# A change to a kernel

A Trainium2 kernel in raw Bass. Each change is traced through the code before it is run; then its result is given, and at the end why.

## The inputs

From the reference program:

~~~python
kernel_name = 'mk_cond_seq_d1_seqx_r4_e9ce3f'
~~~

The reference program's inputs, by name, type and shape:

~~~text
x: float32 [2, 1024, 288]
cond_1152: float32 [2, 288]
L0_cond_w_adaln: float32 [288, 1728]
L0_cond_b_adaln: float32 [1728]
L0_cond_w_qkv: float32 [288, 864]
L0_cond_b_qkv: float32 [864]
L0_cond_w_proj: float32 [288, 288]
L0_cond_b_proj: float32 [288]
L0_cond_w_gate: float32 [288, 4]
L0_cond_w1: float32 [4, 288, 1152]
L0_cond_b1: float32 [4, 1152]
L0_cond_w2: float32 [4, 1152, 288]
L0_cond_b2: float32 [4, 288]
~~~

## The kernel

This version passes the check below. Parts that the changes do not touch are left out, as marked.

~~~python
import math
from contextlib import ExitStack
import concourse.bass as bass
from concourse import mybir
ALU = mybir.AluOpType
ACT = mybir.ActivationFunctionType
AX = mybir.AxisListType
F32 = mybir.dt.float32
F32R = mybir.dt.float32r
F16 = mybir.dt.float16
I32 = mybir.dt.int32
U32 = mybir.dt.uint32
P = 128
B, N, C = 2, 1024, 288
T = B * N
NT = T // P
NH, HD = 16, 18
HP = 32
HA = HD + 1
GH = 4
NG = NH // GH
GG = B * NG
GC = GH * HD
HALF = N // 2
KT = N // P
QT = HALF // P
# ... lines 27 to 37 left out
BIAS_AT = 3 * HP
REM = C - 2 * P
LN_EPS = 1e-6
SCALE = HD ** -0.5
SH_MSA, SC_MSA = 0, C
G_MSA, SH_MLP, SC_MLP = 0, C, 2 * C
PRODUCTS = [(0, 0, 0, 0), (0, 1, 0, 1), (0, 2, 0, 2), (0, 0, 1, 0), (0, 1, 1, 1), (1, 0, 0, 0), (1, 1, 0, 1)]
def f32(ap):
    return ap.bitcast(F32)
def split_weights(eng, hi, lo, raw, done):
# ... lines 48 to 51 left out
    for i, q in enumerate((1, 3)):
        s = slice(q * HP, q * HP + REM)
# ... lines 54 to 56 left out
def load_rows(eng, dst, w, sem):
    eng.dma_start(dst[:, 0:2], w[0:2 * P].rearrange("(k p) n -> p k n", p=P)).then_inc(sem, 16)
    for q in range(4):
        eng.dma_start(dst[q * HP:q * HP + REM, 2], w[2 * P:C]).then_inc(sem, 16)
LOADS = 5
def rounds(*stages, extra=None):
    for r in range(min(0, *(d for d, _ in stages)), NT + max(d for d, _ in stages)):
# ... lines 64 to 68 left out
def build_kernel(nc, x, cond, w_adaln, b_adaln, w_qkv, b_qkv, w_proj, b_proj, w_gate, w1, b1, w2, b2, out):
    outer = ExitStack()
    def sb(stack, name, shape, dt=F32):
        return stack.enter_context(nc.sbuf_tensor(name, shape, dt))
    def far(stack, name, shape, dt=F32):
        return stack.enter_context(nc.sbuf_tensor(name, shape, dt, side="right"))
    def pb(stack, name, shape, dt=F32):
        return stack.enter_context(nc.psum_tensor(name, shape, dt))
    def sem(stack, name):
        return stack.enter_context(nc.semaphore(name))
    o_dram = nc.dram_tensor("o_scratch", (B, 2, P, QT, C), F32, kind="Internal").ap()
# ... lines 80 to 82 left out
    with outer:
# ... lines 84 to 92 left out
        xn_dram = nc.dram_tensor("xn_scratch", (P, NT, WIDE_ROW), F32, kind="Internal").ap()
# ... lines 94 to 99 left out
        with before_experts:
# ... lines 101 to 103 left out
            with setup_and_attention:
                v_aug = sb(setup_and_attention, "v_aug", [P, NT, NH, HA])
                wqk = (sb(setup_and_attention, "wqk_raw", [P, 3, 2, GC]),
                       sb(setup_and_attention, "wqk_hi", [P, 3, 2, GH, HP], F32R),
                       sb(setup_and_attention, "wqk_lo", [P, 2, 2, GH, HP], F32R),
                       sb(setup_and_attention, "bqk", [P, GG, 2]),
                       sem(setup_and_attention, "w_ld"), sem(setup_and_attention, "w_split"),
                       sem(setup_and_attention, "bias_ld"))
                heads = HeadParts(nc, sb, sem, setup_and_attention, x_hi, x_lo, wqk)
                late.stage_in(heads.parts)
                setup(nc, sb, pb, sem, xt, cond, w_adaln, b_adaln, w_qkv, b_qkv, x_hi, x_lo, mod_late, g_mlp, ident,
                      half_neg, v_aug, wqk, heads, outputs_in.tiles)
                late.projection_weights(far, before_experts)
                attention(nc, sb, pb, sem, w_qkv, ident, v_aug, wqk, heads, o_dram, late, outputs_in, mod_late)
# ... lines 118 to 120 left out
class OutputTiles:
# ... lines 122 to 127 left out
    def load(self, sp, t):
        b, half, qt = t // KT, (t % KT) // QT, t % QT
# ... lines 130 to 137 left out
class LateWeights:
# ... lines 139 to 141 left out
    def __init__(self, nc, sem, outer, w_proj, b_proj, w_gate, w1, b1, w2, b2):
# ... lines 143 to 146 left out
        self.tails = nc.dram_tensor("w1_tails", (NE, P, H), F32, kind="Internal").ap()
# ... lines 148 to 161 left out
    def projection_weights(self, far, stack):
        self.wp_hi = [far(stack, f"wp_hi{b}", [P, 3, C], F32R) for b in range(B)]
        self.wp_lo = [far(stack, f"wp_lo{b}", [P, 2, C], F32R) for b in range(B)]
        self.wg = far(stack, "wg", [P, 3, HP])
        self.bp_raw = far(stack, "bp_raw", [2 * HP, C])
        self.bp_g = far(stack, "bp_g", [2 * HP, B, C])
        self.bp = far(stack, "bp", [2 * HP, B, C], F32R)
        self.ones = far(stack, "ones", [2 * HP, P], F32R)
    def add_place(self, flat):
        self.places.append((split_tiles(flat, 3, 2, H, 0), split_tiles(flat, HT, HT, C, 5 * H)))
    def tail_buffers(self, sb, stack):
# ... lines 173 to 175 left out
        self.eb_raw = sb(stack, "eb_raw", [NE * HT, P + HP])
        self.eb_hi = sb(stack, "eb_hi", [NE * HT, P + HP], F32R)
        self.eb_lo = sb(stack, "eb_lo", [NE * HT, P + HP])
    def stage_in(self, parts):
        words = f32(parts[:].rearrange("p a b n -> p (a b n)"))
# ... lines 181 to 186 left out
    def load_tails(self, eng):
        last = self.w1[:, 2 * P:C].rearrange("e r n -> r e n")
        for q in (0, 2, 3):
            eng.dma_start(self.tails[:, q * HP:(q + 1) * HP].rearrange("e r n -> r e n"), last).then_inc(self.tail_ld, 16)
        eng.dma_start(self.eb_raw[:, 0:P], self.b1.rearrange("e (a n) -> (e a) n", n=P)).then_inc(self.eb_ld, 16)
        eng.dma_start(self.eb_raw[:, P:P + HP], self.b2.rearrange("e (a n) -> (e a) n", n=HP)).then_inc(self.eb_ld, 16)
# ... lines 193 to 197 left out
    def store_expert_biases(self, eng):
        eng.wait_ge(self.tail_ld, 48)
        eng.wait_ge(self.eb_ok, 2)
        for e in range(NE):
            s = slice(e * HT, (e + 1) * HT)
            for i, part in enumerate((f32(self.eb_hi[s]), self.eb_lo[s])):
                eng.dma_start(self.tails[e, BIAS_AT + i].rearrange("(a n) -> a n", n=P), part[:, 0:P])\
                   .then_inc(self.tail_st, 16)
                eng.dma_start(self.tails[e, BIAS_AT + 2 + i, 0:C].rearrange("(a n) -> a n", n=HP), part[:, P:P + HP])\
                   .then_inc(self.tail_st, 16)
    def load_tail_chunk(self, eng, i):
        c = slice(i * C, (i + 1) * C)
# ... lines 210 to 220 left out
    def store_tail_chunk(self, eng, i):
        c = slice(i * C, (i + 1) * C)
        eng.wait_ge(self.tl_ok, 2 * (i + 1))
        for e in range(NE):
            eng.dma_start(self.tails[e, HP:2 * HP, c], self.tl_lo[e * REM:(e + 1) * REM]).then_inc(self.tail_st, 16)
    def load_projections(self, eng):
        eng.wait_ge(self.bp_zero, 2)
        for q in range(2):
            eng.dma_start(self.bp_raw[q * HP:q * HP + 1], self.b_proj.rearrange("(a n) -> a n", a=1))\
# ... lines 230 to 237 left out
    def split_projections(self, eng, gate):
        eng.memset(f32(self.ones[:]), 1.0).then_inc(self.bp_ok, 1)
        eng.wait_ge(self.bp_ld, 32)
        eng.tensor_tensor(self.bp_g[:], self.bp_raw[:].unsqueeze(1).broadcast_to([2 * HP, B, C]), gate[0:2 * HP],
# ... lines 242 to 245 left out
        eng.tensor_tensor(self.bp[HP:HP + 1], self.bp_g[HP:HP + 1], f32(self.bp[HP:HP + 1]), ALU.subtract)\
# ... lines 247 to 256 left out
    def load_piece(self, eng, e, i):
# ... lines 258 to 261 left out
        if i < 3:
            c = slice(i * self.PIECE, (i + 1) * self.PIECE)
# ... lines 264 to 268 left out
        else:
            r = slice((i - 3) * self.PIECE, (i - 2) * self.PIECE)
            eng.dma_start(buf[:, :, 0:C], self.w2[e, r].rearrange("(k p) n -> p k n", p=P))\
               .then_inc(self.piece_ld[i % 2], 16)
    def piece(self, e, i):
        (w1s, w2s), raw = self.places[e], self.raw(e, i)
        if i < 3:
            c = slice(i * self.PIECE, (i + 1) * self.PIECE)
            hi, lo = (w[:, :, c] for w in w1s)
        else:
            r = slice(3 * (i - 3), 3 * (i - 2))
# ... lines 280 to 284 left out
    def piece_high(self, act, e, i):
        raw, hi, _ = self.piece(e, i)
# ... lines 287 to 293 left out
    def split_piece(self, pool, e, i):
        raw, hi, _ = self.piece(e, i)
# ... lines 296 to 298 left out
def load_group_weights(sp, w_qkv, wqk_raw, w_ld, g):
# ... lines 300 to 303 left out
    for q in range(4):
        sp.dma_start(wqk_raw[q * HP:q * HP + REM, 2], w_qkv[2 * P:C, 0:2 * C]
                     .rearrange("p (a n) -> p a n", a=2)[:, :, c:c + GC]).then_inc(w_ld, 16)
def split_group_weights(eng, wqk, g):
    wqk_raw, wqk_hi, wqk_lo, _, w_ld, w_split, _ = wqk
    eng.wait_ge(w_ld, 16 * 6 * (g + 1))
    hi = wqk_hi[:, :, :, :, 0:HD].rearrange("p k a h d -> p (k a) h d")
    lo = wqk_lo[:, :, :, :, 0:HD].rearrange("p k a h d -> p (k a) h d")
    raw = wqk_raw[:].rearrange("p k a (h d) -> p (k a) h d", d=HD)
# ... lines 313 to 315 left out
    for i, q in enumerate((1, 3)):
        r = slice(q * HP, q * HP + REM)
# ... lines 318 to 320 left out
class HeadParts:
    Q_LO, Q_HI, K_HI, K_LO = range(4)
    BLOCK = 64
    MAX_ROW = 3 * HD
    STACKS = 3
    def __init__(self, nc, sb, sem, stack, x_hi, x_lo, wqk):
        self.nc, self.x, self.wqk = nc, (x_hi, x_lo), wqk
        self.parts = sb(stack, "parts", [P, 4, 2, HALF], F32R)
        self.proj_f = sb(stack, "proj_f", [P, 2, HALF])
        self.stacks = [sb(stack, f"stack{i}", [P, 2, 2, 2, HALF], F32R) for i in range(2)]
        self.proj_mm = sem(stack, "proj_mm")
        self.proj_ok = sem(stack, "proj_ok")
        self.parts_ok = sem(stack, "parts_ok")
        self.ones_ok = sem(stack, "stack_ones_ok")
        self.stack_ld = [sem(stack, f"stack_ld{h}") for h in range(GH)]
    def parts_count(self, g, u):
        return 4 if g == 0 else 4 + 8 * (g - 1) + 2 * (u + 1)
    def ones_rows(self, pool, i):
        for hh in range(2):
            s = slice(hh * self.BLOCK + HP, (hh + 1) * self.BLOCK)
            pool.memset(f32(self.stacks[i][s, :, 1]), 1.0).then_inc(self.ones_ok, 1)
            pool.wait_ge(self.ones_ok, 2 * i + hh + 1)
    def products(self, g, a, half, bank, some=slice(0, len(PRODUCTS))):
        nc, tok = self.nc, (g // NG) * N + half * HALF
        for i, (xs, xk, ws, wk) in list(enumerate(PRODUCTS))[some]:
            w = self.wqk[1 + ws][:, wk, a].rearrange("p h d -> p (h d)")
            mm = nc.tensor.matmul(bank, w, self.x[xs][:, xk, tok:tok + HALF], start=(i == 0), stop=(i == 6))
        return mm
    def multiply(self, g, u, bank):
        self.products(g, u % 2, u // 2, bank[:]).then_inc(self.proj_mm, 1)
    def high(self, act, g, u, bank):
        half, a = u // 2, u % 2
        act.wait_ge(self.proj_mm, 4 * g + u + 1)
        self.nc.scalar.activation(self.parts[:, (self.Q_HI, self.K_HI)[a], half], bank[:], ACT.Identity,
                                  bias=self.wqk[3][:, g, a:a + 1])
    def whole(self, act, g, u, bank):
        n, a = 4 * g + u, u % 2
        if n >= 2:
            act.wait_ge(self.parts_ok, n - 1)
        self.nc.scalar.activation(self.proj_f[:, u % 2], bank[:], ACT.Identity, bias=self.wqk[3][:, g, a:a + 1])\
            .then_inc(self.proj_ok, 1)
    def low(self, pool, g, u):
        half, a = u // 2, u % 2
# ... lines 364 to 378 stand in the diff
    ctx = ExitStack()
    KC, KN = 96, 3
    wqk_raw, wqk_hi, wqk_lo, bqk, w_ld, w_split, bias_ld = wqk
    with ctx:
        mod_early = sb(ctx, "mod_early", [P, B, 2 * C])
        x_in = sb(ctx, "x_in", [P, NT, C])
        cond_t = sb(ctx, "cond_t", [KC, KN, B])
        sig = sb(ctx, "sig", [KC, KN, B])
        silu = sb(ctx, "silu", [KC, KN, B])
        silu_b = sb(ctx, "silu_b", [KC + 1, KN, B, P])
        wa = sb(ctx, "wa", [KC + 1, KN, MOD])
        bv = sb(ctx, "bv", [P, C])
        wv_raw = sb(ctx, "wv_raw", [P, 3, C])
        wv_hi = sb(ctx, "wv_hi", [P, 3, C], F32R)
        wv_lo = sb(ctx, "wv_lo", [P, 2, C], F32R)
        stats = sb(ctx, "stats", [P, NT, 6])
        mv = sb(ctx, "mv", [P, NT, 2])
        veps = sb(ctx, "veps", [P, NT])
        rstd = sb(ctx, "rstd", [P, NT])
        shift = sb(ctx, "shift", [P, NT])
        xn = sb(ctx, "xn", [P, 2, C])
        xm = sb(ctx, "xm", [P, 2, C])
        mod_ps = [pb(ctx, f"mod_ps{i}", [P, 512]) for i in range(3)]
        t_ps = [pb(ctx, f"t_ps{i}", [P, 3, P]) for i in range(3)]
        v_ps = [pb(ctx, f"v_ps{i}", [P, 512]) for i in range(2)]
# ... lines 404 to 430 left out
        v_ok = sem(ctx, "v_ok")
        MOD_BLOCKS = [(b, j) for b in range(B) for j in (1, 0)] + [(b, j) for b in range(B) for j in range(2, 6)]
        EARLY = 2 * C
        UNITS_AT = (9, 11, 13, 15)
        block = ctx.enter_context(nc.Block())
        @block.sync
        def _(sp):
            for b in range(B):
                sp.dma_start(cond_t[:, :, b], cond[b].rearrange("(k p) -> p k", p=KC)).then_inc(cond_ld, 16)
            for part, cols in enumerate((slice(0, EARLY), slice(EARLY, MOD))):
                sp.dma_start(wa[0:KC, :, cols], w_adaln[:, cols].rearrange("(k p) n -> p k n", p=KC))\
                  .then_inc(wa_ld[part], 16)
                sp.dma_start(wa[KC:KC + 1, KN - 1, cols], b_adaln[cols].rearrange("(a n) -> a n", a=1))\
                  .then_inc(wa_ld[part], 16)
                if part == 0:
                    for i in range(0, NT, 4):
                        sp.dma_start(x_in[:, i:i + 4], xt[:, i:i + 4]).then_inc(x_ld[i // 4], 16)
            load_group_weights(sp, w_qkv, wqk_raw, w_ld, 0)
            sp.wait_ge(bias_zero, 2)
            for h in range(GH):
                for a in range(2):
                    for b in range(B):
                        sp.dma_start(bqk[h * HP:h * HP + HD, b * NG:(b + 1) * NG, a],
                                     b_qkv[a * C:(a + 1) * C].rearrange("(g h d) -> h d g", h=GH, d=HD)[h])\
# ... lines 455 to 461 stand in the diff
            nc.gpsimd.memset(half_neg[:], -0.5).then_inc(const_ok, 1)
            pool.wait_ge(const_ok, 2)
            nc.gpsimd.affine_select(out=ident[:], in_=ident[:], compare_op=ALU.not_equal, fill=1.0, base=0,
                                    pattern=[[-1, P]], channel_multiplier=1).then_inc(const_ok, 1)
            pool.wait_ge(wv_ld, 16 * LOADS)
            split_weights(pool, wv_hi[:], wv_lo[:], wv_raw[:], (wv_ok, 0))
            nc.gpsimd.memset(bqk[:, :, 0], 0.0).then_inc(bias_zero, 1)
            nc.gpsimd.memset(bqk[:, :, 1], 1.0).then_inc(bias_zero, 1)
            nc.gpsimd.memset(f32(wqk_hi[:]), 0.0).then_inc(bias_zero, 1)
            nc.gpsimd.memset(f32(wqk_lo[:]), 0.0).then_inc(bias_zero, 1)
            pool.wait_ge(bias_zero, 4)
            for i in range(2):
                heads.ones_rows(pool, i)
            def roots(b):
                s = slice(b * KT, (b + 1) * KT)
                pool.wait_ge(veps_ok, b + 1)
                nc.gpsimd.tensor_tensor(rstd[:, s], veps[:, s], half_neg[:, s], ALU.pow).then_inc(rstd_ok, 1)
            roots(0)
            def add_shift(t):
                pool.wait_ge(xm_ok, t + 1)
                if t >= 4:
                    pool.wait_ge(t_ok, t - 3)
                nc.gpsimd.tensor_tensor(h[:, t % 4, 0:C], xm[:, t % 2], mod_early[:, t // KT, SH_MSA:SH_MSA + C],
                                        ALU.add).then_inc(h_ok, 1)
            def first_group(r):
# ... lines 487 to 491 left out
                if r - 2 in UNITS_AT:
                    heads.low(pool, 0, UNITS_AT.index(r - 2))
            rounds((2, add_shift), extra=first_group)
        @block.scalar
        def _(act):
            load_rows(act, wv_raw, w_qkv[:, 2 * C:3 * C], wv_ld)
            act.dma_start(bv[:], b_qkv[2 * C:3 * C].rearrange("(a n) -> a n", a=1).broadcast_to([P, C]))\
               .then_inc(bv_ld, 16)
            act.wait_ge(cond_ld, 32)
            nc.scalar.activation(sig[:], cond_t[:], ACT.Exp, scale=-1.0).then_inc(exp_ok, 1)
            def normalise(t):
                act.wait_ge(shift_ok, 2 * (t // KT) + 2)
                if t >= 2:
                    act.wait_ge(xm_ok, t - 1)
                nc.scalar.activation(xn[:, t % 2], x_in[:, t], ACT.Identity, scale=rstd[:, t:t + 1],
                                     bias=shift[:, t:t + 1]).then_inc(xn_ok, 1)
            def remainder(t):
                act.wait_ge(h_ok, t + 1)
                rem = h[:, t % 4, 2 * P:C].unsqueeze(1).broadcast_to([P, 3, REM])
                nc.scalar.copy(h[:, t % 4, C:3 * P].rearrange("p (q c) -> p q c", q=3), rem).then_inc(rem_ok, 1)
            def high_part(t):
                act.wait_ge(t_ok, t + 1)
                nc.scalar.copy(x_hi[:, :, t * P:(t + 1) * P], t_ps[t % 3][:]).then_inc(hi_ok, 1)
            def first_group(r):
                if r - 1 in UNITS_AT:
                    u = UNITS_AT.index(r - 1)
                    if u == 0:
                        act.wait_ge(bias_ld, 16 * 16)
# ... lines 520 to 525 stand in the diff
            nc.vector.memset(v_aug[:, :, :, HD:HA], 1.0)
            dve.wait_ge(exp_ok, 1)
            nc.vector.tensor_scalar(sig[:], sig[:], 1.0, None, ALU.add).then_inc(silu_step, 1)
            dve.wait_ge(silu_step, 1)
            nc.vector.reciprocal(sig[:], sig[:]).then_inc(silu_step, 1)
            dve.wait_ge(silu_step, 2)
            nc.vector.tensor_tensor(silu[:], cond_t[:], sig[:], ALU.mult).then_inc(silu_step, 1)
            dve.wait_ge(silu_step, 3)
            for k in range(KN):
                nc.vector.tensor_copy(silu_b[0:KC, k], silu[:, k].unsqueeze(2).broadcast_to([KC, B, P]))\
                  .then_inc(silu_ok, 1)
            def tile_stats(t):
                dve.wait_ge(x_ld[t // 4], 16)
                nc.vector.bn_stats(stats[:, t], x_in[:, t]).then_inc(stat_ok, 1)
            def tile_moments(t):
                dve.wait_ge(stat_ok, t + 1)
                nc.vector.bn_aggr(mv[:, t], stats[:, t]).then_inc(mv_ok, 1)
            def variances(b):
                s = slice(b * KT, (b + 1) * KT)
                dve.wait_ge(mv_ok, (b + 1) * KT)
                nc.vector.tensor_scalar(veps[:, s], mv[:, s, 1], LN_EPS, None, ALU.add).then_inc(veps_ok, 1)
            def shifts(b):
                s = slice(b * KT, (b + 1) * KT)
                dve.wait_ge(rstd_ok, b + 1)
                nc.vector.tensor_tensor(shift[:, s], mv[:, s, 0], rstd[:, s], ALU.mult).then_inc(shift_ok, 1)
# ... lines 551 to 575 left out
            def low_parts(t):
                s = slice(t * P, (t + 1) * P)
                dve.wait_ge(hi_ok, t + 1)
                nc.vector.tensor_tensor(x_lo[:, :, s], t_ps[t % 3][:, 0:2], f32(x_hi[:, 0:2, s]), ALU.subtract)
                nc.vector.tensor_tensor(x_hi[2 * HP:P, 2, s], t_ps[t % 3][2 * HP:P, 2], f32(x_hi[2 * HP:P, 2, s]),
                                        ALU.subtract).then_inc(lo_ok, 1)
            def values(t):
                dve.wait_ge(v_mm, t + 1)
                nc.vector.tensor_tensor(v_aug[:, t, :, 0:HD], v_ps[t % 2][:, 0:C].rearrange("p (h d) -> p h d", d=HD),
                                        bv[:].rearrange("p (h d) -> p h d", d=HD), ALU.add).then_inc(v_ok, 1)
# ... lines 586 to 599 left out
        def _(pe):
            def modulation(i):
# ... lines 602 to 606 left out
                for k in range(KN):
                    rows = slice(0, KC + (k == KN - 1))
                    mm = nc.tensor.matmul(mod_ps[i % 3][:, 0:C], silu_b[rows, k, b], wa[rows, k, j * C:(j + 1) * C],
# ... lines 610 to 623 left out
            def values(t):
# ... lines 625 to 627 left out
                for i, (xs, xk, ws, wk) in enumerate(PRODUCTS):
# ... lines 629 to 631 left out
            def beside(r):
                if 2 * B + r < len(MOD_BLOCKS):
                    modulation(2 * B + r)
                if r in UNITS_AT:
# ... lines 636 to 639 left out
                    if u >= 2:
                        pe.wait_ge(heads.proj_ok, u - 1)
                    pe.wait_ge(lo_ok, QT * (u // 2 + 1))
                    heads.multiply(0, u, mod_ps[u % 2])
            rounds((11, values), (4, transposes), extra=beside)
STEPS = 2 * KT
PAIRS = GH // 2
BLOCKS = 2 * GH * QT
# ... lines 648 to 651 left out
PROJ_AT = (1, 4, 7, 10)
UNITS = len(PROJ_AT)
def score_item(g, st, h):
    before = sum(GH * STEPS + UNITS * (i + 2 < GG) for i in range(g))
    return UNITS + before + GH * st + h + sum(st > at for at in PROJ_AT if g + 2 < GG)
def proj_item(g, u):
    return u if g == 1 else score_item(g - 2, PROJ_AT[u], GH - 1) + 1
class MaxPlan:
    def __init__(self):
        self.lead, self.steps, self.last = [], [[] for _ in range(STEPS * GG)], []
        self.rows_at, self.out_at, self.count, self.block = {}, {}, 0, 0
        self.maxima(self.lead, BLOCKS)
        self.turn(self.lead, "rows", 0)
        self.maxima(self.lead, AHEAD)
        due = []
        for t, items in enumerate(self.steps):
# ... lines 668 to 670 left out
            for turn in due:
                self.turn(items, "rows", turn)
# ... lines 673 to 678 left out
        self.turn(self.last, "out", 2 * GG - 1)
    def maxima(self, items, upto):
        while self.block < min(upto, 2 * GG * BLOCKS):
            n = PAIR_BLOCKS
            if self.block + n > upto:
                break
            items.append((self.count, "max", self.block // BLOCKS, self.block % BLOCKS, n))
            self.block, self.count = self.block + n, self.count + 1
    def turn(self, items, kind, turn):
        (self.rows_at if kind == "rows" else self.out_at)[turn] = self.count
        items.append((self.count, kind, turn, 0, 0))
        self.count += 1
def attention(nc, sb, pb, sem, w_qkv, ident, v_aug, wqk, heads, o_dram, late, outputs_in, mod_late):
    ctx = ExitStack()
    with ctx:
        wqk_raw, _, _, _, w_ld, w_split, _ = wqk
        proj_mm, parts_ok, stack_ld = heads.proj_mm, heads.parts_ok, heads.stack_ld
        heads.stacks.append(sb(ctx, "stack2", [P, 2, 2, 2, HALF], F32R))
        stack = heads.stacks
        negmax = sb(ctx, "negmax", [P, 2, BLOCKS])
        rowmax = sb(ctx, "rowmax", [P, 2, GH * QT])
        rows_hi = sb(ctx, "rows_hi", [GH * QT, 2, P], F32R)
        rows_lo = sb(ctx, "rows_lo", [GH * QT, 2, P], F32R)
        probs = sb(ctx, "probs", [P, 2, GH, HALF])
# ... lines 703 to 709 stand in the diff
        o_ps = pb(ctx, "o_ps", [P, HALF])
        zero_ok = sem(ctx, "zero_ok")
        max_mm = sem(ctx, "max_mm")
        max_free = sem(ctx, "max_free")
# ... lines 714 to 720 stand in the diff
        o_evac = sem(ctx, "o_evac")
        rsum_ok = sem(ctx, "rsum_ok")
        out_st = outputs_in.stored
        plan = MaxPlan()
        def max_bank(n):
            return m_ps[n % 2][:, 0]
        block = ctx.enter_context(nc.Block())
        @block.sync
        def _(sp):
            def load_w(g):
                if g < GG:
                    sp.wait_ge(w_split, 4 * g)
                    load_group_weights(sp, w_qkv, wqk_raw, w_ld, g)
            def load_stack(g):
                if g >= heads.STACKS:
                    sp.wait_ge(slot_mm, score_item(g - heads.STACKS, STEPS - 1, GH - 1) + 1)
                heads.load_stack(sp, g)
# ... lines 738 to 752 stand in the diff
                sp.dma_start(o_dram[g // NG, half, :, :, c:c + GC],
# ... lines 754 to 760 stand in the diff
                    store(g - 1, 1)
                load_rows_of_max(g, 1)
                if g == 1:
                    late.load_tails(sp)
                if g == 2:
                    late.store_expert_biases(sp)
                if 2 <= g < 2 + H // C:
                    late.store_tail_chunk(sp, g - 2)
                if 1 <= g < 1 + H // C:
                    late.load_tail_chunk(sp, g - 1)
                if g == GG - 2:
                    for h in range(GH):
                        sp.wait_ge(stack_ld[h], 48 * GG)
                    late.load_projections(sp)
                    for i in (0, 1):
                        late.load_piece(sp, 0, i)
                if g == GG - 1:
                    for i in (4, 5):
                        late.load_piece(sp, 0, i)
                store(g, 0)
                if g + 1 < GG:
                    load_rows_of_max(g + 1, 0)
                if g + 2 < GG:
                    load_stack(g + 2)
                if g == GG - 2:
                    for i in (2, 3):
                        late.load_piece(sp, 0, i)
            for half in range(2):
                sp.wait_ge(out_st[half], 16 * (GG - 1))
            for t in range(outputs_in.BUFS):
                outputs_in.load(sp, t)
            store(GG - 1, 1)
        @block.gpsimd
        def _(pool):
            def split_w(g):
                if g < GG:
                    if g == 1:
                        pool.wait_ge(proj_mm, 4)
                    else:
                        pool.wait_ge(slot_mm, proj_item(g - 1, UNITS - 1) + 1)
                    split_group_weights(pool, wqk, g)
            def parts(g, u):
                half, a = u // 2, u % 2
                hi, lo = ((heads.Q_HI, heads.Q_LO), (heads.K_HI, heads.K_LO))[a]
                pool.wait_ge(slot_free, S_BANKS + proj_item(g, u) + 1)
                if u == 0:
                    for h in range(GH):
                        pool.wait_ge(stack_ld[h], 48 * g)
                nc.gpsimd.tensor_copy(heads.parts[:, hi, half], heads.proj_f[:, u % 2]).then_inc(parts_ok, 1)
# ... lines 810 to 822 stand in the diff
                    late.split_tail_chunk(nc.gpsimd, g - 3)
            pool.wait_ge(slot_mm, proj_item(GG - 1, UNITS - 1) + 1)
            late.split_projections(nc.gpsimd, mod_late[:, :, G_MSA:G_MSA + C])
            for i in range(late.PIECES):
                late.split_piece(nc.gpsimd, 0, i)
        @block.scalar
        def _(act):
            act.sem_inc(slot_free, S_BANKS)
            def project(g, u):
                k = proj_item(g, u)
                act.wait_ge(slot_mm, k + 1)
                act.wait_ge(parts_ok, heads.parts_count(g, u) - 4)
                nc.scalar.activation(heads.proj_f[:, u % 2], s_ps[k % S_BANKS][:], ACT.Identity,
                                     bias=wqk[3][:, g, u % 2:u % 2 + 1]).then_inc(slot_free, 1)
            def exponential(g, st, h):
                k = score_item(g, st, h)
                act.wait_ge(slot_mm, k + 1)
                if h == 0:
                    act.wait_ge(pv_free, 16 * g + st + 1)
                nc.scalar.activation(probs[:, st % 2, h], s_ps[k % S_BANKS][:], ACT.Exp, scale=SCALE)\
                  .then_inc(slot_free, 1)
            def out_of_bank(turn):
                act.wait_ge(pv_free, 2 + KT * (turn + 1))
                if turn >= 2:
                    act.wait_ge(max_mm, plan.out_at[turn - 2] + 1)
# ... lines 848 to 853 stand in the diff
                        exponential(g, st, h)
                    if st == 0 and g >= 1:
                        out_of_bank(2 * g - 1)
                    if st == KT:
                        out_of_bank(2 * g)
                    if st in PROJ_AT and g + 2 < GG:
                        project(g + 2, PROJ_AT.index(st))
            out_of_bank(2 * GG - 1)
        @block.vector
        def _(dve):
            nc.vector.memset(o_ps[:], 0.0).then_inc(zero_ok, 1)
            dve.sem_inc(max_free, 2)
            def maxima(n, turn, first, count):
                half = turn % 2
                dve.wait_ge(max_mm, n + 1)
                nc.vector.tensor_reduce(negmax[:, half, first:first + count], m_ps[n % 2][:], AX.X, ALU.max, negate=True)\
                  .then_inc(max_free, 1)
                if first + count == BLOCKS:
                    dve.wait_ge(max_free, 2 + n + 1)
                    nc.vector.tensor_reduce(rowmax[:, half].rearrange("p (h b) -> p b h", h=2),
                                            negmax[:, half].rearrange("p (b k h) -> p b h k", k=2, h=2), AX.X, ALU.min)\
                      .then_inc(rowmax_ok, 1)
            def rows(n, turn):
                g, half = turn // 2, turn % 2
                bank = max_bank(n)
                dve.wait_ge(max_mm, n + 1)
                if g >= 1:
                    dve.wait_ge(rows_ld[half], 64 * g)
                nc.vector.tensor_copy(rows_hi[:, half], bank[0:GH * QT, 0:P]).then_inc(rows_step, 1)
                dve.wait_ge(rows_step, turn + 1)
                nc.vector.tensor_tensor(rows_lo[:, half], bank[0:GH * QT, 0:P], f32(rows_hi[:, half]),
                                        ALU.subtract).then_inc(max_free, 1)
            def normalise(n, turn):
                g, half = turn // 2, turn % 2
                o = max_bank(n).rearrange("p (t c) -> p t c", c=HP)
                dve.wait_ge(max_mm, n + 1)
                nc.vector.reciprocal(rsum[:, half], o[:, :, HD]).then_inc(rsum_ok, 1)
                dve.wait_ge(rsum_ok, turn + 1)
                if g >= 1:
                    dve.wait_ge(out_st[half], 16 * g)
                nc.vector.tensor_tensor(o_norm[:, half], o[:, :, 0:HD],
                                        rsum[:, half].unsqueeze(2).broadcast_to([P, QT * GH, HD]),
                                        ALU.mult).then_inc(max_free, 1)
            def item(n, kind, turn, first, count):
                if kind == "max":
                    maxima(n, turn, first, count)
                elif kind == "rows":
                    rows(n, turn)
                else:
                    normalise(n, turn)
            for items in (plan.lead, *plan.steps, plan.last):
                for it in items:
                    item(*it)
        @block.tensor
        def _(pe):
            pe.sem_inc(pv_free, 2)
            def project(g, u, some):
                k = proj_item(g, u)
                if some.start == 0:
                    if u == 0:
                        pe.wait_ge(w_split, 4 * (g + 1))
                    pe.wait_ge(slot_free, k + 1)
                mm = heads.products(g, u % 2, u // 2, s_ps[k % S_BANKS][:], some)
                if some.stop == len(PRODUCTS):
                    mm.then_inc(slot_mm, 1)
            def maxima(n, turn, first, count):
                g, half = turn // 2, turn % 2
                s = g % heads.STACKS
                pe.wait_ge(max_free, n + 1)
                for i in range(count):
                    if half == 0 and (first + i) % (BLOCKS // PAIRS) == 0:
                        for hh in range(2):
                            pe.wait_ge(stack_ld[2 * ((first + i) // (BLOCKS // PAIRS)) + hh], 48 * (g + 1))
                    hh, kh, qt, j = ((first + i) % 2, (first + i) // 2 % 2, (first + i) // 4 % QT,
                                     (first + i) // (4 * QT))
                    r = slice(hh * heads.BLOCK, hh * heads.BLOCK + heads.MAX_ROW)
                    mm = nc.tensor.matmul(m_ps[n % 2][:, i], stack[s][r, j, 0, half, qt * P:(qt + 1) * P], stack[s][r, j, 1, kh],
                                          start=True, stop=True)
                mm.then_inc(max_mm, 1)
            def rows(n, turn):
                pe.wait_ge(max_free, n + 1)
                pe.wait_ge(rowmax_ok, turn + 1)
                nc.tensor.transpose(max_bank(n)[0:GH * QT, 0:P], rowmax[:, turn % 2], ident[:]).then_inc(max_mm, 1)
            def outputs(n, turn):
                pe.wait_ge(max_free, n + 1)
                pe.wait_ge(o_evac, turn + 1)
                for t in range(QT):
                    mm = nc.tensor.transpose(max_bank(n)[:, t * P:(t + 1) * P], o_sb[:, turn % 2, t * P:(t + 1) * P],
                                             ident[:])
                mm.then_inc(max_mm, 1)
            def item(n, kind, turn, first, count):
                if kind == "max":
                    maxima(n, turn, first, count)
                elif kind == "rows":
                    rows(n, turn)
                else:
                    outputs(n, turn)
            def scores(g, st, j):
                half, kt, s = st // KT, st % KT, g % heads.STACKS
                if kt == 0:
                    pe.wait_ge(rows_ld[half], 64 * (g + 1))
                for hh in range(2):
                    k = score_item(g, st, 2 * j + hh)
                    pe.wait_ge(slot_free, k + 1)
                    r = slice(hh * heads.BLOCK, hh * heads.BLOCK + heads.MAX_ROW + 2)
                    nc.tensor.matmul(s_ps[k % S_BANKS][:], stack[s][r, j, 1, kt // QT, (kt % QT) * P:(kt % QT + 1) * P],
                                     stack[s][r, j, 0, half], start=True, stop=True).then_inc(slot_mm, 1)
            def values(g, st):
                half, kt = st // KT, st % KT
                pe.wait_ge(slot_free, S_BANKS + score_item(g, st, GH - 1) + 1)
                if kt == 0:
                    n = 2 * g + half
                    if n == 0:
                        pe.wait_ge(zero_ok, 1)
                    else:
                        pe.wait_ge(o_evac, n)
                tile = (g // NG) * KT + kt
                for h in range(GH):
                    mm = nc.tensor.matmul(o_ps[h * HP:h * HP + HA], v_aug[:, tile, (g % NG) * GH + h],
                                          probs[:, st % 2, h], start=(kt == 0), stop=(kt == KT - 1))
# ... lines 974 to 981 stand in the diff
                    scores(g, st, 0)
                    for it in items[:1]:
                        item(*it)
                    if st >= 1:
                        values(g, st - 1)
                    elif g >= 1:
                        values(g - 1, STEPS - 1)
                    scores(g, st, 1)
                    for it in items[1:2]:
                        item(*it)
                    unit = PROJ_AT.index(st) if st in PROJ_AT and g + 2 < GG else None
                    if unit is not None:
                        project(g + 2, unit, slice(0, 4))
                    for it in items[2:]:
                        item(*it)
                    if unit is not None:
                        project(g + 2, unit, slice(4, len(PRODUCTS)))
            values(GG - 1, STEPS - 1)
            for it in plan.last:
                item(*it)
def between(nc, sb, pb, sem, xt, ot, outputs_in, mod_late, ident, half_neg, xn_dram, gate_bank, logits, late, x1_st):
    ctx = ExitStack()
    DEEP = X1_BUFS
    QUAD = P // HP
    PIECES_FROM = 11
    with ctx:
# ... lines 1008 to 1050 left out
        def _(sp):
            def load(t):
                if t >= 4:
                    sp.wait_ge(to_mm, t - 3)
                    if t == KT:
                        for half in range(2):
                            sp.wait_ge(outputs_in.stored[half], 16 * GG)
# ... lines 1058 to 1068 left out
            def piece(r):
                i, odd = divmod(r - PIECES_FROM, 2)
# ... lines 1071 to 1078 left out
        def _(pool):
# ... lines 1080 to 1092 left out
            def piece(r):
                i, odd = divmod(r - PIECES_FROM - 3, 2)
# ... lines 1095 to 1098 left out
        def _(act):
# ... lines 1100 to 1126 left out
            def piece(r):
                i, odd = divmod(r - PIECES_FROM - 3, 2)
# ... lines 1129 to 1133 left out
        def _(dve):
            def attn_low(t):
                dve.wait_ge(ohi_ok, t + 1)
                nc.vector.tensor_tensor(ot_lo[:, t % 3], to_ps[t % 3][:, 0:2], f32(ot_hi[:, t % 3, 0:2]), ALU.subtract)
                nc.vector.tensor_tensor(ot_hi[2 * HP:P, t % 3, 2], to_ps[t % 3][2 * HP:P, 2],
                                        f32(ot_hi[2 * HP:P, t % 3, 2]), ALU.subtract).then_inc(olo_ok, 1)
# ... lines 1140 to 1162 left out
            def logits_of_quad(r):
                q, at = divmod(r - 16, QUAD)
# ... lines 1165 to 1167 left out
                q, at = divmod(r - 18, QUAD)
                if at == QUAD - 1 and 0 <= q < NT // QUAD:
                    dve.wait_ge(quad_mm, 2 * q + 2)
                    nc.vector.tensor_copy(logits[:, q * QUAD:(q + 1) * QUAD],
                                          back_ps.rearrange("p (t e) -> p t e", e=HP)[:, :, 0:NE]).then_inc(quad_ok, 1)
# ... lines 1173 to 1175 left out
        def _(pe):
# ... lines 1177 to 1183 left out
            def project(t):
                pe.wait_ge(olo_ok, t + 1)
                if t == 0:
                    pe.wait_ge(late.wp_ok, 5 * B)
                    pe.wait_ge(late.bp_ok, 5)
                if t >= 2:
                    pe.wait_ge(x1_ok, t - 1)
                nc.tensor.matmul(y_ps[t % 2][:, 0:C], late.ones[:], late.bp[:, t // KT], start=True, stop=False)
                for i, (xs, xk, ws, wk) in enumerate(PRODUCTS):
                    mm = nc.tensor.matmul(y_ps[t % 2][:, 0:C], (ot_hi, ot_lo)[xs][:, t % 3, xk],
                                          (late.wp_hi, late.wp_lo)[ws][t // KT][:, wk],
                                          start=False, stop=(i == 6))
                mm.then_inc(y_mm, 1)
# ... lines 1197 to 1203 left out
            def gate_quad(q):
# ... lines 1205 to 1209 left out
                for k in range(3):
                    for i in range(QUAD):
                        mm = nc.tensor.matmul(quad_ps[i * HP:(i + 1) * HP], late.wg[:, k], x_t[:, q % 2, i, k],
# ... lines 1213 to 1217 left out
            def gates(r):
                q, at = divmod(r - 15, QUAD)
                if at == QUAD - 1 and 0 <= q < NT // QUAD:
                    gate_quad(q)
                q, at = divmod(r - 17, QUAD)
                if at == QUAD - 1 and 0 <= q < NT // QUAD:
                    quad_logits(q)
            rounds((17, lambda t: None), (13, x_transposes), (4, project), (1, attn_transposes), extra=gates)
def mixture(nc, sb, pb, sem, out, xn_dram, g_mlp, ident, gate_bank, logits, late, weights, add_st):
    ctx = ExitStack()
# ... lines 1228 to 1232 left out
    cw_dram = nc.dram_tensor("cw_scratch", (P, NT, NE), F32, kind="Internal").ap()
    cw_rows = cw_dram.rearrange("p t e -> (p t) e")
    with ctx:
# ... lines 1236 to 1356 left out
        def _(sp):
# ... lines 1358 to 1364 left out
        def _(pool):
# ... lines 1366 to 1430 left out
        def _(act):
# ... lines 1432 to 1469 left out
        def _(dve):
# ... lines 1471 to 1474 left out
            for i in range(NE):
                for js, beat in ((slice(0, i), ALU.is_gt), (slice(i + 1, NE), ALU.is_ge)):
# ... lines 1477 to 1569 left out
            for i in range(2 * NE):
                if i >= 2:
                    dve.wait_ge(table_mm, i - 1)
                rows = row_of[:, i // 2, (i % 2) * KT:(i % 2 + 1) * KT]
                nc.vector.tensor_tensor(hot_b[:, i % 2], iota_b[:].unsqueeze(1).broadcast_to(by_row),
                                        rows.unsqueeze(2).broadcast_to(by_row), ALU.is_equal)\
# ... lines 1576 to 1602 left out
            def x_low(j):
                rem = slice(2 * HP, BIAS_AT)
# ... lines 1605 to 1608 left out
            def hidden_low(j):
                for c in range(UP):
                    s = slice(3 * c, 3 * (c + 1))
# ... lines 1612 to 1642 left out
        def _(pe):
# ... lines 1644 to 1667 left out
            def up(j):
# ... lines 1669 to 1677 left out
                for c in range(UP):
                    if j >= 1:
                        pe.wait_ge(gelu_ok, UP * (j - 1) + c + 1)
                    for i, (xs, xk, ws, wk) in enumerate(PRODUCTS):
# ... lines 1682 to 1693 left out
            def down(j):
# ... lines 1695 to 1699 left out
                for ht in range(HT):
                    if ht % 3 == 0:
                        pe.wait_ge(htlo_ok, UP * j + ht // 3 + 1)
                    for i, (hs, ws) in enumerate(((ht_hi, 0), (ht_hi, 1), (ht_lo, 0))):
# ... lines 1704 to 1718 left out
def kernel(**inputs):
# ... lines 1720 to 1724 left out
    for name in _INS:
        a = np.ascontiguousarray(inputs[name])
        arrays[f"in_{name}"] = a
        args.append(nc.dram_tensor(f"in_{name}", a.shape, mybir.dt.from_np(a.dtype), kind="ExternalInput").ap())
    out = nc.dram_tensor("out", (B, N, C), F32, kind="ExternalOutput").ap()
# ... lines 1730 to 1732 left out
~~~

## The check

Each version is built for the chip and then run in the instruction-level simulator with its race detector on. The run must end, and the outputs must be finite and agree with the reference within bounds. A version can fail by a data race, a semaphore race, a deadlock, NaN or inf, wrong values, a read of memory that it has not written, or a refusal by the build. The simulator fills memory that was never written with NaN and refuses most reads of bytes that still belong to an earlier tile.

## Change 1, to the kernel above

~~~diff
--- before.py
+++ after.py
@@ -364,15 +364,15 @@
         pool.wait_ge(self.proj_ok, 4 * g + u + 1)
         pool.tensor_tensor(self.parts[:, (self.Q_LO, self.K_LO)[a], half], self.proj_f[:, u % 2],
                            f32(self.parts[:, (self.Q_HI, self.K_HI)[a], half]), ALU.subtract).then_inc(self.parts_ok, 1)
-    def load_stack(self, sp, g):
-        sp.wait_ge(self.parts_ok, self.parts_count(g, 3))
-        sp.wait_ge(self.ones_ok, 2 * min(g + 1, self.STACKS))
+    def load_stack(self, eng, g, some=range(GH)):
+        eng.wait_ge(self.parts_ok, self.parts_count(g, 3))
+        eng.wait_ge(self.ones_ok, 2 * min(g + 1, self.STACKS))
         kinds = (slice(self.Q_HI, self.K_HI + 1), slice(self.Q_HI, self.K_LO + 1, 2), slice(self.Q_LO, self.K_HI + 1, 2))
-        for h in range(GH):
+        for h in some:
             for q, kind in enumerate(kinds):
                 row = (h % 2) * self.BLOCK + q * HD
-                sp.dma_start(f32(self.stacks[g % self.STACKS][row:row + HD, h // 2]).rearrange("p a b n -> p a (b n)"),
-                             f32(self.parts[h * HP:h * HP + HD, kind]).rearrange("p a b n -> p a (b n)"))\
+                eng.dma_start(f32(self.stacks[g % self.STACKS][row:row + HD, h // 2]).rearrange("p a b n -> p a (b n)"),
+                              f32(self.parts[h * HP:h * HP + HD, kind]).rearrange("p a b n -> p a (b n)"))\
                   .then_inc(self.stack_ld[h], 16)
 def setup(nc, sb, pb, sem, xt, cond, w_adaln, b_adaln, w_qkv, b_qkv, x_hi, x_lo, mod_late, g_mlp, ident, half_neg, v_aug,
           wqk, heads, h):
@@ -455,7 +455,7 @@
                           .then_inc(bias_ld, 16)
             sp.wait_ge(w_split, 4)
             load_group_weights(sp, w_qkv, wqk_raw, w_ld, 1)
-            heads.load_stack(sp, 0)
+            heads.load_stack(sp, 0, (0, 1))
         @block.gpsimd
         def _(pool):
             nc.gpsimd.memset(ident[:], 0.0).then_inc(const_ok, 1)
@@ -520,6 +520,7 @@
                     heads.high(act, 0, u, mod_ps[u % 2])
                     heads.whole(act, 0, u, mod_ps[u % 2])
             rounds((5, high_part), (3, remainder), (0, normalise), extra=first_group)
+            heads.load_stack(act, 0, (2, 3))
         @block.vector
         def _(dve):
             nc.vector.memset(silu_b[KC:KC + 1, KN - 1], 1.0).then_inc(silu_ok, 1)
@@ -703,7 +704,6 @@
         o_sb = sb(ctx, "o_sb", [P, 2, HALF])
         rsum = sb(ctx, "rsum", [P, 2, QT * GH])
         o_norm = sb(ctx, "o_norm", [P, 2, QT * GH, HD])
-        rows_dram = nc.dram_tensor("rows_scratch", (GG, 2, 2, 2, PAIRS * QT, P), F32, kind="Internal").ap()
         late.tail_buffers(sb, ctx)
         s_ps = [pb(ctx, f"s_ps{i}", [P, HALF]) for i in range(S_BANKS)]
         m_ps = [pb(ctx, f"m_ps{i}", [P, 2, HALF]) for i in range(2)]
@@ -714,7 +714,6 @@
         rowmax_ok = sem(ctx, "rowmax_ok")
         rows_step = sem(ctx, "rows_step")
         rows_ld = [sem(ctx, f"rows_ld{i}") for i in range(2)]
-        rows_st = [sem(ctx, f"rows_st{i}") for i in range(2)]
         slot_mm = sem(ctx, "slot_mm")
         slot_free = sem(ctx, "slot_free")
         pv_free = sem(ctx, "pv_free")
@@ -738,15 +737,14 @@
             def load_rows_of_max(g, half):
                 sp.wait_ge(max_free, 2 + plan.rows_at[2 * g + half] + 1)
                 for part, rows in enumerate((rows_hi, rows_lo)):
-                    sp.dma_start(rows_dram[g, half, part].rearrange("a b n -> (a b) n"), f32(rows[:, half]))\
-                      .then_inc(rows_st[half], 16)
-                sp.wait_ge(rows_st[half], 32 * (g + 1))
-                for part in range(2):
                     for hh in range(2):
                         row = hh * heads.BLOCK + heads.MAX_ROW + part
-                        sp.dma_start(f32(stack[g % heads.STACKS][row:row + 1, :, 0, half]),
-                                     rows_dram[g, half, part, hh].rearrange("(a j t) n -> a j (t n)", a=1, j=PAIRS))\
-                          .then_inc(rows_ld[half], 16)
+                        for j in range(PAIRS):
+                            r = slice((hh * PAIRS + j) * QT, (hh * PAIRS + j + 1) * QT)
+                            sp.dma_start(f32(stack[g % heads.STACKS][row:row + 1, j, 0, half])
+                                         .rearrange("a (t n) -> a t n", t=QT),
+                                         f32(rows[r, half]))\
+                              .then_inc(rows_ld[half], 16)
             def store(g, half):
                 sp.wait_ge(max_free, 2 + plan.out_at[2 * g + half] + 1)
                 c = (g % NG) * GC
@@ -754,7 +752,7 @@
                              o_norm[:, half].rearrange("p (t h) d -> p t (h d)", h=GH)).then_inc(out_st[half], 16)
             load_w(2)
             load_rows_of_max(0, 0)
-            load_stack(1)
+            heads.load_stack(sp, 1, (2, 3))
             for g in range(GG):
                 load_w(g + 3)
                 if g >= 1:
@@ -810,13 +808,14 @@
                 pool.wait_ge(parts_ok, heads.parts_count(g, u) - 1)
                 nc.gpsimd.tensor_tensor(heads.parts[:, lo, half], heads.proj_f[:, u % 2],
                                         f32(heads.parts[:, hi, half]), ALU.subtract).then_inc(parts_ok, 1)
-            heads.ones_rows(pool, 2)
             split_w(1)
             late.clear_bias_rows(nc.gpsimd)
             for g in range(1, GG):
                 for u in range(UNITS):
                     parts(g, u)
                 split_w(g + 1)
+                if g == 1:
+                    heads.ones_rows(pool, 2)
                 if g - 2 == 1:
                     late.split_expert_biases(nc.gpsimd)
                 if 1 <= g - 2 < 1 + H // C:
@@ -848,6 +847,7 @@
                 nc.scalar.copy(o_sb[:, turn % 2], o_ps[:]).then_inc(o_evac, 1)
             for u in range(UNITS):
                 project(1, u)
+            heads.load_stack(act, 1, (0, 1))
             for g in range(GG):
                 for st in range(STEPS):
                     for h in range(GH):
@@ -974,8 +974,9 @@
                 mm.then_inc(pv_free, 1)
             for i, it in enumerate(plan.lead):
                 item(*it)
-                if i in (2, 5, 8, 11):
-                    project(1, i // 3, slice(0, len(PRODUCTS)))
+                if 3 <= i < 3 + 2 * UNITS:
+                    unit, second = divmod(i - 3, 2)
+                    project(1, unit, slice(4, len(PRODUCTS)) if second else slice(0, 4))
             for g in range(GG):
                 for st in range(STEPS):
                     items = plan.steps[STEPS * g + st]
~~~

### Trace

1. Hunks in order.
- `load_stack` takes an engine and a subset `some` of heads. It touches `stacks`, `parts`, `stack_ld[h]`, `parts_ok` and `ones_ok`.
- Setup, sync queue: group 0 loads heads 0 and 1 only.
- Setup, scalar queue: group 0 loads heads 2 and 3 after its rounds.
- `rows_dram` is removed.
- `rows_st` is removed.
- `load_rows_of_max` now copies `rows_hi`/`rows_lo` from SBUF straight into the stack rows, with a new inner loop over `j in range(PAIRS)`, each DMA adding 16 to `rows_ld[half]`.
- Attention, sync: group 1 loads heads 2 and 3.
- Pool: `ones_rows(pool, 2)` moves from the front to the end of the g = 1 trip.
- Scalar: group 1 loads heads 0 and 1 after the four `project(1, u)`.
- Tensor lead: each group 1 projection unit is cut into products 0..3 and 4..6, at i = 3..10.

2. Can the scalar queue read `parts` too early for group 0? `eng.wait_ge(self.parts_ok, self.parts_count(g, 3))` waits for 4, and `low` adds one per unit after `pool.wait_ge(self.proj_ok, 4 * g + u + 1)`. `proj_ok` is raised by `whole`, which follows `high` on the strict FIFO scalar engine. All four units are covered. `ones_ok` needs 2, and setup gives 4 for stacks 0 and 1.

3. `stack_ld[0]` now gets 48 from sync (group 0) and 48 from scalar (group 1). Could the two mix under the wait for 48? Scalar's group 1 load waits for `parts_ok` at 4 + 0 + 8 = 12. The first group 1 increment comes from `parts(1, 0)`, which runs `pool.wait_ge(stack_ld[h], 48 * g)` with g = 1 for all four heads. So group 0 has fully landed before any group 1 load goes out. Group 2 needs `parts_ok` 20, behind `parts(2, 0)` and its wait for 96. The same wait protects `parts` from being overwritten under a reading DMA.

4. Does the scalar load of group 1 close a cycle? It waits for pool's `parts(1, 3)`, which needs `slot_free` from scalar's `project(1, 3)`, already earlier in its queue, plus group 0 loads issued in setup. Tensor's units need `w_split` 8 from `split_w(1)`, which waits only for `proj_mm` 4. Nothing there depends on an exponential, so no cycle.

5. `ones_rows(pool, 2)`: who needs it first? Group 2's load waits for `ones_ok` 6, and for `parts_ok` 20, produced in pool's g = 2 trip. The memset comes after `split_w(2)`, which waits for `slot_mm` at `proj_item(1, 3) + 1` = 4. The memset writes rows 32..63 and 96..127 at index 1, and stack loads write rows 0..53 and 64..117 afterwards, held by the wait. The counts 5 and 6 match `2 * i + hh + 1` with i = 2.

6. Tensor lead: i = 3 gives (unit 0, first half), i = 4 (0, second), i = 10 (3, second). `slice(0, 4)` has start 0 and takes the waits; `slice(4, 7)` has stop 7 and raises `slot_mm`. Product 0 has `start` and product 6 `stop`. Max items between the halves go to `m_ps`, another bank, so the open accumulation group keeps its bits. BLOCKS is 32, so the lead holds enough items if PAIR_BLOCKS is 2, as `m_ps` with two slots suggests; its definition is left out.

7. Direct row copy, addressing. `rows[r, half]` is [4, 128] on partitions r, with r = 0..3, 4..7, 8..11, 12..15 for (hh, j) = (0,0), (0,1), (1,0), (1,1). The old path used `(a b)` with a = hh and b = j·QT + t, which is the same order. The destination is one partition, [1, 4, 128], with free steps inside the row; the source's partition step is in dim 0, so the DMA page's rule on later partition steps is kept. The ranks differ (3 against 2) with equal element counts of 512; no printed line shows whether the builder minds, so this stays open.

8. Source readiness: `sp.wait_ge(max_free, 2 + plan.rows_at[...] + 1)` follows the subtract into `rows_lo`, which itself waits on `rows_step` for `rows_hi`. Both source buffers are complete at issue.

9. Now the count on `rows_ld[half]`. Before: 2 parts × 2 hh = 4 DMAs, 64 per group. After: 2 parts × 2 hh × 2 j = 8 DMAs, 8 × 16 = 128 per group. The consumers are outside the diff: tensor's `pe.wait_ge(rows_ld[half], 64 * (g + 1))` and vector's `dve.wait_ge(rows_ld[half], 64 * g)`.

10. Trip g = 0, half 0: sync issues eight DMAs without a wait between them, heading for 128. Tensor proceeds at 64. The Trainium skill's DMA page says completion is not FIFO per issuing engine and that an intermediate value does not tell which bytes have landed. So the 64 can be made of increments from any of the eight, and the missing ones may include either part of the very row the score matmul contracts: `r` spans MAX_ROW + 2 = 56 rows, both row-max rows among them.

11. Trip g = 1, half 0: tensor waits for 128, which group 0 alone supplies. Scores of group 1 are then not ordered against any row copy of group 1. Vector's rewrite of `rows_hi[:, 0]` waits for 64, where group 0's eight DMAs add up to 128. Last trip g = 7: tensor waits for 512, but groups 0..3 alone give 512. Does another wait cover it? The `rows_st` waits that stalled sync are gone and nothing else tests `rows_ld` in the printed lines. The fault stands.

12. Which form is met first? At the earliest tensor wait, value 64 lies in the middle of eight unordered DMAs on one semaphore, so different increments can meet it. The wait stands ahead of the unordered stack read it should protect. The data race on stack rows follows from the same count, and is the nearest alternative; a read of an unwritten row needs an unlucky timing. A deadlock is excluded, because every wait is too low rather than too high.

13. Weighing: the head split, the moved ones rows and the split projections close. The doubled number of `rows_ld` increments against unchanged thresholds does not. The forecast is a semaphore race at the `rows_ld` wait, with a data race on the row-max rows second.

Verdict before the run: it fails with a semaphore race (chance of passing: 3 in 100).

### Result

The version failed with a semaphore race.

~~~text
SemaphoreRace: PE (I-3729) waits for semaphore $177 rows_ld0 >= 64, which can be met by SP (I-916) (incremented it to 16), SP (I-917) (incremented it to 32), SP (I-918) (incremented it to 48), SP (I-919) (incremented it to 64) and also by SP (I-920) (incremented it to 80), SP (I-921) (incremented it to 96), SP (I-922) (incremented it to 112), SP (I-923) (incremented it to 128): on hardware the wait may pass after either.
~~~

## Trying a fix

Steps 9 and 10 found this fault: PE (I-3729) is the `rows_ld[half]` wait in `scores`, and SP (I-916) to (I-923) are the eight row copies reaching 128. A repair can supply 128 per group there and in vector's `rows`; joining the copies again would undo the change.

~~~diff
--- before.py
+++ after.py
@@ -879,5 +879,5 @@
                 dve.wait_ge(max_mm, n + 1)
                 if g >= 1:
-                    dve.wait_ge(rows_ld[half], 64 * g)
+                    dve.wait_ge(rows_ld[half], 128 * g)
                 nc.vector.tensor_copy(rows_hi[:, half], bank[0:GH * QT, 0:P]).then_inc(rows_step, 1)
                 dve.wait_ge(rows_step, turn + 1)
@@ -952,5 +952,5 @@
                 half, kt, s = st // KT, st % KT, g % heads.STACKS
                 if kt == 0:
-                    pe.wait_ge(rows_ld[half], 64 * (g + 1))
+                    pe.wait_ge(rows_ld[half], 128 * (g + 1))
                 for hh in range(2):
                     k = score_item(g, st, 2 * j + hh)
~~~

Each wait now counts all eight copies of every group up to the one it needs. The next group's copies follow `max_free`, which vector raises only after its own wait for 128 * g, so their increments come after those counted. No wait asks for more than has been issued, so no deadlock follows. The remaining risk is a second fault in the moved `ones_rows` or the split head loads, whose counts close in the printed code. Chance of passing: 88 in 100.

The patched version passed the check.

The run confirms that 128 at both waits closes the race, and the check found no second fault; the patched version was not run on a chip. The patch cures the fault and keeps the whole change. "joining the copies again would undo the change" is too strong: it would take back only the loop over `j`, not the removal of `rows_dram` or the other hunks. The vector hunk was not tested alone.

## Why change 1 failed

The rule is in the message and in the Trainium skill's DMA page: completion is not FIFO per issuing engine, and DMAs in flight that share a semaphore fill each other's count. Before the change a wait asked for everything issued up to its group, and the vector wait kept two groups' counts apart. A chip would be exposed too: matmuls could read row-max rows that have not landed.

The trace in hindsight. The forecast was right. Steps 9 and 10 decided it, and both hold. Step 4 is wrong that `split_w(1)` waits only for `proj_mm` 4: `split_group_weights` also waits for `w_ld` at 192. Setup issues those loads, so the wait closes no cycle. The open doubt of step 7, ranks 3 against 2 in the row copy, is settled: the program was built, and the patched version keeps both operands. Step 11's faults, the too-low thresholds from group 1 on and at the vector rewrite, come from the same count, and the patched version has neither.

To carry over. When a loop splits one DMA into several on the same semaphore, recount the increments per round and compare them with every wait on that semaphore, including waits on other engines that the diff does not show as changed.
